# A change to a kernel

A Trainium2 kernel in raw Bass. Each change is traced through the code before it is run; then its result is given, and at the end why.

## The inputs

From the reference program:

~~~python
kernel_name = 'mk_cond_resid_d4_seqx_r4_0da226'
~~~

The reference program's inputs, by name, type and shape:

~~~text
x: float32 [2, 1024, 256]
cond_64: float32 [2, 64]
fside_16xSxS_0: float32 [16, 1024, 1024]
mask_BxS_bf1: bool [2, 1024]
mask_BxS_bk0: bool [2, 1024]
L0_cond_g_norm: float32 [256]
L0_cond_Wq: float32 [256, 1024]
L0_cond_Wkv: float32 [256, 128]
L0_cond_q_scale: float32 [64]
L0_cond_k_scale: float32 [64]
L0_cond_null_attn_bias: float32 [16]
L0_cond_w0: float32 [1, 256]
L0_cond_b0: float32 [256]
L0_cond_g0: float32 [256]
L0_cond_w1: float32 [256, 256]
L0_cond_b1: float32 [256]
L0_cond_g1: float32 [256]
L0_cond_w2: float32 [256, 16]
L0_cond_b2: float32 [16]
L0_cond_Wout: float32 [1024, 256]
L0_cond_g_out: float32 [256]
L1_cond_g_in: float32 [256]
L1_cond_null_attn_bias: float32 [16]
L1_cond_Wq: float32 [256, 1024]
L1_cond_Wkv: float32 [256, 128]
L1_cond_Wo: float32 [1024, 256]
L1_cond_g_out: float32 [256]
L2_cond_wt: float32 [8, 256]
L2_cond_wg: float32 [8, 64]
L2_cond_w_gate: float32 [8, 256, 128]
L2_cond_w_up: float32 [8, 256, 128]
L2_cond_w_down: float32 [8, 128, 256]
L2_cond_sw_gate: float32 [256, 256]
L2_cond_sw_up: float32 [256, 256]
L2_cond_sw_down: float32 [256, 256]
L3_cond_wt: float32 [8, 256]
L3_cond_wg: float32 [8, 64]
L3_cond_w_gate: float32 [8, 256, 128]
L3_cond_w_up: float32 [8, 256, 128]
L3_cond_w_down: float32 [8, 128, 256]
L3_cond_sw_gate: float32 [256, 256]
L3_cond_sw_up: float32 [256, 256]
L3_cond_sw_down: float32 [256, 256]
~~~

## The kernel

This version passes the check below. Parts that the changes do not touch are left out, as marked.

~~~python
import concourse.bass as bass
from concourse import mybir
from contextlib import ExitStack
F32 = mybir.dt.float32
F16 = mybir.dt.float16
I32 = mybir.dt.int32
U8 = mybir.dt.uint8
ALU = mybir.AluOpType
ACT = mybir.ActivationFunctionType
AX = mybir.AxisListType.X
P = 128
B, S, D = 2, 1024, 256
H, DH = 16, 64
INNER = H * DH
TILES = S // P
KC = D // P
HU = 4
HG = H // HU
UNITS = HG * B
STEPS = 2 * TILES
UW = HU * DH
E, M = 8, 128
SM = 256
G = 64
# ... lines 25 to 27 left out
WS = 256.0
# ... lines 29 to 32 left out
class Plan:
    def __init__(self):
        self.steps = STEPS * UNITS * HU
        self.groups = []
        self.first_group = []
# ... lines 38 to 42 left out
        self.first_group.append(len(self.groups))
    def tile(self, n):
        return (n // (UNITS * HU)) % TILES
    def layer(self, n):
        return n // (UNITS * HU * TILES)
    def unit(self, n):
# ... lines 49 to 54 stand in the diff
    plan = Plan()
    N = plan.steps
    ctx = ExitStack()
    with ctx:
        def sb(name, shape, dt=F32):
            return ctx.enter_context(nc.sbuf_tensor(name, shape, dt))
# ... lines 61 to 69 left out
        wkv = [sb(f"wkv{i}", [P, 2, KC, 2 * DH], F16) for i in range(2)]
        wo = [sb(f"wo{i}", [P, 2, INNER // P, D], F16) for i in range(2)]
        stage = sb("stage", [P, 2, 2048])
        k_a = [sb(f"k_a{i}", [P, B, S], F16) for i in range(2)]
        k_b = [sb(f"k_b{i}", [P, B, S], F16) for i in range(2)]
        v_s = [sb(f"v_s{i}", [P, B * TILES, 2, DH], F16) for i in range(2)]
# ... lines 76 to 81 left out
        xt = sb("xt", [P, 2, 2, B, KC, P], F16)
        xn = sb("xn", [P, B, D])
# ... lines 84 to 86 left out
        k_d = sb("k_d", [P, B, 2 * DH])
        k_sq = sb("k_sq", [P, B, DH])
        k_ss = sb("k_ss", [P, B])
# ... lines 90 to 97 stand in the diff
        d_null = sb("d_null", [P, HU])
        p_null = sb("p_null", [P, HU])
        denom = sb("denom", [P, HU])
        r_den = sb("r_den", [P, HU])
        o_null = sb("o_null", [P, HU, DH])
        o_raw = sb("o_raw", [P, HU, DH])
        o_n = sb("o_n", [P, HU, DH])
        ot_hi = sb("ot_hi", [P, UW], F16)
        ot_lo = sb("ot_lo", [P, UW], F16)
        y_acc = sb("y_acc", [P, B, D])
# ... lines 108 to 110 left out
        y_n = sb("y_n", [P, D])
        y_g = sb("y_g", [P, D])
        ident = sb("ident", [P, P])
        mhalf = sb("mhalf", [P, 16])
        k_scale = sb("k_scale", [P, DH])
# ... lines 116 to 122 stand in the diff
        kn_a = sb("kn_a", [P, 2], F16)
        kn_b = sb("kn_b", [P, 2], F16)
        g_in = [sb(f"g_in{i}", [P, KC]) for i in range(2)]
        g_out = [sb(f"g_out{i}", [P, D]) for i in range(2)]
        mask_words = probs[:, 0, :].bitcast(I32).rearrange("p (l n) -> p l n", l=2)
# ... lines 128 to 142 left out
        wt_n = sb("wt_n", [E, 2, D])
        wg_n = sb("wg_n", [E, 2, G])
        cond_n = sb("cond_n", [B, G])
        wt_s = sb("wt_s", [P, 2, 2, KC, E], F16)
# ... lines 147 to 153 stand in the diff
        gl = [sb(f"gl{i}", [P, CHUNK, E]) for i in range(6)]
        gm = [sb(f"gm{i}", [P, CHUNK]) for i in range(6)]
# ... lines 156 to 168 left out
        off_base, off_size, at = {}, {}, 0
# ... lines 170 to 173 left out
        tp = [pb(f"tp{i}", [P, 512]) for i in range(2)]
        op = pb("op", [P, 512])
        aux = pb("aux", [P, 512])
        def sems(part, names):
            return {name: sem(part + "_" + name) for name in names.split()}
        setup = sems("setup", """mhalf ident rel kn0 place ones penalty big pad nss nrinv nkd nt nka nkb
# ... lines 180 to 187 left out
        job_done = sem("job_done")
# ... lines 189 to 224 left out
        job_end = []
        for jn, (_, ends_, gain, per) in enumerate(jobs):
# ... lines 227 to 238 left out
        def load_job(eng, jn):
            if jn >= 2:
                eng.wait_ge(job_done, job_end[jn - 2])
# ... lines 242 to 244 left out
        def load_bias(eng, g):
            step, hg = g // HG, g % HG
            layer, t = step // TILES, step % TILES
            w = P * (t + 1)
            if g >= 2:
                eng.wait_ge(s["biased"], UNITS // HG * HU * (g - 1))
            if layer == 0:
                if step == 0:
                    eng.wait_ge(table_in[hg], 16)
                src = table[hg * HU:(hg + 1) * HU, :, (TILES - 1 - t) * P + P - 1:TILES * P + P - 1]\
                    .rearrange("h p j -> p h j")
            else:
                src = a["fside_16xSxS_0"][hg * HU:(hg + 1) * HU, t * P:(t + 1) * P, 0:w]\
                    .rearrange("h p j -> p h j")
            eng.dma_start(bias[:, g % 2, :, 0:w], src).then_inc(s_bias[g % 2], 16)
        HEAD_LOADS = 13
# ... lines 261 to 267 stand in the diff
            load_job(sp, 0)
            load_job(sp, 1)
# ... lines 270 to 275 left out
            for hg in range(HG):
                dst = bass.AP(table.tensor, hg * HU * P * (TAB + P), [[P * (TAB + P), HU], [TAB + P + 1, P], [1, TAB]])
                sp.dma_start(dst, tab[hg * HU:(hg + 1) * HU, :].unsqueeze(1).to_broadcast([HU, P, TAB]))\
                    .then_inc(table_in[hg], 16)
# ... lines 280 to 294 left out
        def _(pool):
# ... lines 296 to 320 left out
            def piece(n):
                jn, hi, lo, at_, w, gain, gc = pieces[n]
# ... lines 323 to 329 left out
                gp.tensor_tensor(lo, src, hi, ALU.subtract).then_inc(job_done, 1)
# ... lines 331 to 342 left out
            gp.tensor_scalar(null_r[:, :], null_r[:, :], 1e12, 1.0, ALU.min, ALU.mult).then_inc(setup["nrinv"], 1)
            rel_rstd(0)
            split_to(job_end[1])
            rel_rstd(1)
            split_to(job_end[2])
            for n in range(FIRST, LAST):
# ... lines 349 to 367 stand in the diff
                    if u >= 1:
                        pool.wait_ge(s["ot"], u)
# ... lines 370 to 380 stand in the diff
                    gp.tensor_scalar(q_r[:, :], q_r[:, :], 1e12 / WS, 1.0, ALU.min, ALU.mult).then_inc(s["q_r"], 1)
                g, at_g = divmod(n + 8, 2 * HU)
                if at_g == 0 and TILES * HG <= g < STEPS * HG:
# ... lines 384 to 388 left out
                if k == 3 and 0 <= m < NU:
                    u = m
# ... lines 391 to 396 stand in the diff
                    gp.tensor_tensor(denom[:, :], rows[:, u % 2, :], p_null[:, :], ALU.add).then_inc(s["denom"], 1)
                    if u >= 1:
                        pool.wait_ge(s["o_raw"], u)
                    gp.tensor_tensor(o_null[:, :, :], null_v[:, :].unsqueeze(1).to_broadcast([P, HU, DH]),
                                     p_null[:, :].unsqueeze(2).to_broadcast([P, HU, DH]), ALU.mult)\
                        .then_inc(s["o_null"], 1)
# ... lines 403 to 413 stand in the diff
                        gp.tensor_tensor(x_t, x_t, y_g[:, :], ALU.add).then_inc(s["x_new"], 1)
                if k == 1 and split[0] < job_end[9] and n >= 2 * HU * (2 * (pieces[split[0]][0] - 3) + 1):
                    split_to(split[0] + 1)
            split_to(job_end[9])
            pool.wait_ge(s["biased"], N)
# ... lines 419 to 425 left out
        def _(act):
            ac = nc.scalar
            for i, v in enumerate(("w0", "b0", "g0", "b1", "g1")):
                act.dma_start(rvec[:, i, :], bcast(a["L0_cond_" + v], D)).then_inc(s_in["rel"], 16)
            act.dma_start(k_scale[:, :], bcast(a["L0_cond_k_scale"], DH)).then_inc(s_in["head"], 16)
            act.dma_start(q_scale[:, :], bcast(a["L0_cond_q_scale"], DH)).then_inc(s_in["head"], 16)
            for i, pre in ((0, "L0_cond_"), (1, "L1_cond_")):
                act.dma_start(g_in[i][:, :], a[pre + ("g_norm" if i == 0 else "g_in")].rearrange("(k p) -> p k", p=P),
                              allow_slow_non_contiguous=True).then_inc(s_in["head"], 16)
                act.dma_start(g_out[i][:, :], bcast(a[pre + "g_out"], D)).then_inc(s_in["head"], 16)
# ... lines 436 to 450 left out
            for r in range(2):
                act.wait_ge(setup["z"], r + 1)
                ac.activation(re, rh, ACT.Exp, scale=-1.0).then_inc(setup["exp"], 1)
                for kc in range(KC):
                    act.wait_ge(setup["pt"], KC * r + kc + 1)
                    ac.activation(rht[:, kc, :, :].rearrange("p k n -> p (k n)"), sc[kc][:, :], ACT.Copy)\
                        .then_inc(setup["t"], 1)
            for n in range(FIRST, LAST):
                m, k = divmod(n, HU)
                i = n + 1
                if 0 <= i < N:
# ... lines 462 to 464 left out
                    if i >= 2:
                        act.wait_ge(s["pt"], plan.groups_done(i - 2))
                    if i % HU == 0 and u >= 2:
                        act.wait_ge(s["denom"], u - 1)
# ... lines 469 to 532 stand in the diff
                    if cn >= 2 and kc == 0:
                        act.wait_ge(f["gu"], EB * (cn - 1))
                    ac.activation(mx_hi[:, cn % 2, kc, :], bank[:, :], ACT.Copy).then_inc(f["xt_hi"], 1)
            def gate_exp(cn):
                act.wait_ge(f["shifted"], cn + 1)
                ac.activation(gl[1][:, :, :], gl[0][:, :, :], ACT.Exp).then_inc(f["exp"], 1)
            x_hi(0)
            gate_exp(0)
            for en in range(2 * CHUNKS * EB):
# ... lines 542 to 545 left out
                ac.activation(g_t, sc[en % 2][:, 0:512], ACT.Copy, scale=0.01 / WS).then_inc(f["tenth"], 1)
# ... lines 547 to 549 left out
                ac.activation(h_hi[:, en % 2, :], h_f[:, en % 2, :], ACT.Copy).then_inc(f["h_hi"], 1)
# ... lines 551 to 555 left out
        def _(dve):
# ... lines 557 to 627 left out
            for n in range(FIRST, LAST):
                m, k = divmod(n, HU)
                i = n + 2
                if 0 <= i < N:
# ... lines 632 to 635 left out
                    if i >= 2:
                        dve.wait_ge(s["probs"], i - 1)
# ... lines 638 to 645 left out
                    ve.tensor_tensor_reduce(out=biased[:, i % 2, 0:w], in0=sc[i % 2][:, 0:w],
                                            in1=bias[:, g % 2, i % HU, 0:w], scale=-1.0,
# ... lines 648 to 654 stand in the diff
                                     aux[:, 0:UW].rearrange("p (h d) -> p h d", h=HU),
                                     q_r[:, :].unsqueeze(2).to_broadcast([P, HU, DH]), ALU.mult).then_inc(s["q_nd"], 1)
                for T in range(STEPS):
# ... lines 658 to 664 stand in the diff
                            last = ve.bn_stats(st6[:, bt, :], x[:, tiles[bt], :])
                        link(last)
# ... lines 667 to 684 stand in the diff
                            dve.wait_ge(s["kv_r"], T + 1)
                            for bt in range(B):
                                last = ve.scalar_tensor_tensor(k_d[:, bt, 0:DH], kv_ps[:, bt, 0:DH],
                                                               k_r[:, bt:bt + 1], k_scale[:, :], ALU.mult, ALU.mult)
                            last.then_inc(s["kv_d"], 1)
# ... lines 690 to 707 stand in the diff
                    if u >= 2:
                        dve.wait_ge(s["d_null"], u - 1)
# ... lines 710 to 751 stand in the diff
                        .then_inc(s["q_ss"], 1)
# ... lines 753 to 763 stand in the diff
            def x_lo(cn):
                for kc, bank in enumerate((op, aux)):
                    dve.wait_ge(f["xt_hi"], KC * cn + kc + 1)
                    ve.tensor_tensor(mx_lo[:, cn % 2, kc, :], bank[:, :], mx_hi[:, cn % 2, kc, :], ALU.subtract)\
                        .then_inc(f["xt_lo"], 1)
            def over_e(t_):
                return t_[:, :].unsqueeze(2).to_broadcast([P, CHUNK, E])
            def gate_shift(cn):
# ... lines 772 to 778 left out
                ve.tensor_tensor(gl[0][:, :, :], gl[2][:, :, :], over_e(gm[0]), ALU.subtract).then_inc(f["shifted"], 1)
# ... lines 780 to 840 left out
        def _(pe):
            te = nc.tensor
            def three(out_, l_hi, l_lo, r_hi, r_lo, first, last):
                te.matmul(out_, l_hi, r_hi, start=first, stop=False)
                te.matmul(out_, l_hi, r_lo, start=False, stop=False)
                return te.matmul(out_, l_lo, r_hi, start=False, stop=last)
# ... lines 847 to 853 left out
            for l in range(2):
                for kc in range(KC):
                    at_ = (l * KC + kc) * E
# ... lines 857 to 860 left out
            for l in range(2):
                for b in range(B):
                    at_ = 64 + (l * B + b) * E
                    last = te.matmul(op[:, at_:at_ + E], cond_b[:, b, :], wg_t[:, l, :], start=True, stop=True)
            last.then_inc(setup["lg"], 1)
            for r in range(2):
                pe.wait_ge(setup["h"], r + 1)
                for kc in range(KC):
                    for k in range(TILES):
                        last = te.transpose(sc[kc][:, k * P:(k + 1) * P], rh[:, k, kc * P:(kc + 1) * P], ident[:, :])
                    last.then_inc(setup["pt"], 1)
# ... lines 872 to 888 left out
            def take_aux(*after):
                for sem_, value in free:
                    pe.wait_ge(sem_, value)
                free[:] = after
            def pv(gi):
                n, j0, nb = plan.groups[gi]
# ... lines 895 to 917 stand in the diff
                    if i == 0:
                        pe.wait_ge(setup["penalty"], 2)
                        pe.wait_ge(setup["mm"], 3)
                    if h == 0:
                        pe.wait_ge(s["q_dup"], u + 1)
                        pe.wait_ge(s["q_lo"], u + 1)
                        if u % UNITS == 0:
                            pe.wait_ge(s["k_lo"], u // UNITS + 1)
                    if i >= 2:
                        pe.wait_ge(s["biased"], i - 1)
                    cols = slice(h * P, (h + 1) * P)
                    w = P * (t + 1)
                    for c0 in range(0, w, 512):
                        cw = min(512, w - c0)
                        o_ = sc[i % 2][:, c0:c0 + cw]
                        te.matmul(o_, q_a[:, u % 2, cols], k_a[layer][:, bt, c0:c0 + cw], start=True, stop=False)
# ... lines 934 to 978 stand in the diff
                    pe.wait_ge(s["q_dup"], u + 1)
                    if u == 0:
                        pe.wait_ge(setup["big"], 1)
                    for h in range(HU):
                        cols = slice(h * P, (h + 1) * P)
                        te.matmul(aux[:, h:h + 1], q_a[:, u % 2, cols], kn_a[:, layer:layer + 1], start=True, stop=False)
# ... lines 985 to 1026 stand in the diff
                    take_aux((s["q_nd"], u + 1) if u < U0 else (s["q_na"], u - U0 + 1))
                    if hg == 0:
                        pe.wait_ge(s["xt_lo"], T + 1)
                        if T % TILES == 0:
                            pe.wait_ge(job_done, job_end[3 * layer])
                    for kc in range(KC):
                        cols = slice(hg * UW, (hg + 1) * UW)
                        last = three(aux[:, 0:UW], xt[:, T % 2, 0, bt, kc, :], xt[:, T % 2, 1, bt, kc, :],
# ... lines 1035 to 1040 stand in the diff
                    if cn == 0:
                        for sem_, value in free:
                            pe.wait_ge(sem_, value)
                        pe.wait_ge(s["x_new"], STEPS * B)
                    else:
                        pe.wait_ge(f["xt_lo"], KC * (cn - 1) + kc + 1)
# ... lines 1047 to 1053 left out
                    last.then_inc(f["xt"], 1)
            def logits(cn):
                layer = cn // CHUNKS
                pe.wait_ge(f["xt_lo"], KC * (cn + 1))
                for i_ in range(CHUNK):
                    cols = slice(i_ * P, (i_ + 1) * P)
# ... lines 1060 to 1081 left out
            def down(en):
# ... lines 1083 to 1090 left out
                for i_ in range(CHUNK):
                    if i_ % 2 == 0 and en >= 1:
                        pe.wait_ge(f["y"], CHUNK * (en - 1) + i_ + 2)
                    cols = slice(i_ * P, (i_ + 1) * P)
# ... lines 1095 to 1126 left out
~~~

## The check

Each version is built for the chip and then run in the instruction-level simulator with its race detector on. The run must end, and the outputs must be finite and agree with the reference within bounds. A version can fail by a data race, a semaphore race, a deadlock, NaN or inf, wrong values, a read of memory that it has not written, or a refusal by the build. The simulator fills memory that was never written with NaN and refuses most reads of bytes that still belong to an earlier tile.

## Change 1, to the kernel above

~~~diff
--- before.py
+++ after.py
@@ -49,6 +49,8 @@
         return n // HU
     def of(self, n):
         return range(self.first_group[n], self.first_group[n + 1])
+    def at(self, n):
+        return list(self.of(n)) if 0 <= n < self.steps else []
     def groups_done(self, n):
         return self.first_group[n + 1]
 def model(nc, a, out):
@@ -90,8 +92,8 @@
         k_r = sb("k_r", [P, B])
         biased = sb("biased", [P, 2, S])
         probs = sb("probs", [P, 2, S])
-        p_hi = sb("p_hi", [P, 3, 4 * P], F16)
-        p_lo = sb("p_lo", [P, 3, 4 * P], F16)
+        p_hi = sb("p_hi", [P, 4, 4 * P], F16)
+        p_lo = sb("p_lo", [P, 4, 4 * P], F16)
         neg_null = sb("neg_null", [P, 2, HU])
         neg_max = sb("neg_max", [P, 2, HU])
         rows = sb("rows", [P, 2, HU])
@@ -116,7 +118,7 @@
         q_scale = sb("q_scale", [P, DH])
         null_b = [sb(f"null_b{i}", [P, H]) for i in range(2)]
         null_k = sb("null_k", [P, DH])
-        null_kd = sb("null_kd", [P, 2, 2 * DH])
+        null_kd = p_hi[:, 0, :].bitcast(F32).rearrange("p (l n) -> p l n", l=2)
         null_v = sb("null_v", [P, DH])
         null_sq = sb("null_sq", [P, DH])
         null_r = sb("null_r", [P, 1])
@@ -147,7 +149,7 @@
         wt_f = sb("wt_f", [P, 2, KC, E])
         wg_t = sb("wg_t", [G, 2, E])
         cond_t = sb("cond_t", [G, B])
-        cond_b = sb("cond_b", [G, B, P])
+        cond_b = p_lo[0:G, 0, :].bitcast(F32).rearrange("p (b n) -> p b n", b=B)
         lg_half = sb("lg_half", [P, 2, B, E])
         place = sb("place", [P, E])
         mx_hi, mx_lo = (t_[:, :, :].rearrange("p a (k n) -> p a k n", k=KC) for t_ in (k_a[0], k_b[0]))
@@ -261,7 +263,7 @@
         NU = N // HU
         U0 = NU // 2
         STEP_N = UNITS * HU
-        FIRST, LAST = -16, N + 8
+        FIRST, LAST = -20, N + 8
         block = ctx.enter_context(nc.Block())
         @block.sync
         def _(sp):
@@ -349,19 +351,19 @@
                 m, k = divmod(n, HU)
                 for T in range(STEPS):
                     n0 = T * STEP_N
-                    if n == n0 - 15:
+                    if n == n0 - 18:
                         pool.wait_ge(s["x_st"], T + 1)
                         link(gp.tensor_scalar(rstd[:, :], mv[:, :, 1], EPS, 0.0, ALU.add, ALU.add))
                         gp.tensor_tensor(rstd[:, :], rstd[:, :], mhalf[:, 0:B], ALU.pow).then_inc(s["x_rs"], 1)
-                    if n == n0 - 9 and T < TILES:
+                    if n == n0 - 12 and T < TILES:
                         pool.wait_ge(s["kv_act"], 3 * (T + 1))
                         link(gp.tensor_tensor(k_r[:, :], k_ss[:, :], mhalf[:, 0:B], ALU.pow))
                         gp.tensor_scalar(k_r[:, :], k_r[:, :], 1e12 / WS, 1.0, ALU.min, ALU.mult)\
                             .then_inc(s["kv_r"], 1)
-                    if n == n0 - 7 and T < TILES:
+                    if n == n0 - 10 and T < TILES:
                         pool.wait_ge(s["kv_d"], T + 1)
                         gp.tensor_copy(k_d[:, :, DH:2 * DH], k_d[:, :, 0:DH]).then_inc(s["k_dup"], 1)
-                if k == 0 and 1 <= m <= NU:
+                if k == 1 and 1 <= m <= NU:
                     u = m - 1
                     pool.wait_ge(s["o_raw"], u + 1)
                     pool.wait_ge(s["r_den"], u + 1)
@@ -370,11 +372,11 @@
                     gp.tensor_tensor(o_n[:, :, :], o_raw[:, :, :],
                                      r_den[:, :].unsqueeze(2).to_broadcast([P, HU, DH]), ALU.mult)\
                         .then_inc(s["o_n"], 1)
-                if k == 0 and 0 <= m + 1 < NU:
-                    u = m + 1
+                if k == 3 and 0 <= m + 2 < NU:
+                    u = m + 2
                     pool.wait_ge(s["q_hi"], u + 1)
                     gp.tensor_copy(q_a[0:DH, u % 2, :], q_b[0:DH, u % 2, :]).then_inc(s["q_dup"], 1)
-                if k == 2 and 0 <= m + 2 < U0:
+                if k == 1 and 0 <= m + 2 < U0:
                     u = m + 2
                     pool.wait_ge(s["q_ss"], u + 1)
                     link(gp.tensor_tensor(q_r[:, :], q_ss[:, :], mhalf[:, 0:HU], ALU.pow))
@@ -391,6 +393,8 @@
                     pool.wait_ge(s["probs"], HU * (u + 1))
                     gp.tensor_tensor(d_null[:, :], neg_max[:, u % 2, :], neg_null[:, u % 2, :], ALU.subtract)\
                         .then_inc(s["d_null"], 1)
+                if k == 0 and 1 <= m <= NU:
+                    u = m - 1
                     pool.wait_ge(s["p_null"], u + 1)
                     if u >= 1:
                         pool.wait_ge(s["r_den"], u)
@@ -403,11 +407,11 @@
                 for p_ in range(STEPS * B):
                     T, bt = divmod(p_, B)
                     mu = T * UNITS + (HG - 1) * B + bt
-                    if n == HU * (mu + 1) + 3:
+                    if n == HU * (mu + 2):
                         pool.wait_ge(s["y_st"], p_ + 1)
                         link(gp.tensor_scalar(y_rs[:, :], y_mv[:, 1:2], EPS, 0.0, ALU.add, ALU.add))
                         gp.tensor_tensor(y_rs[:, :], y_rs[:, :], mhalf[:, 0:1], ALU.pow).then_inc(s["y_rs"], 1)
-                    if n == HU * (mu + 2) + 1:
+                    if n == HU * (mu + 2) + 2:
                         pool.wait_ge(s["y_n"], p_ + 1)
                         link(gp.tensor_tensor(y_g[:, :], y_n[:, :], g_out[T // TILES][:, :], ALU.mult))
                         x_t = x[:, bt * TILES + T % TILES, :]
@@ -469,64 +473,69 @@
                     ac.activation(probs[:, i % 2, 0:w], biased[:, i % 2, 0:w], ACT.Exp,
                                   bias=neg_max[:, u % 2, i % HU:i % HU + 1], scale=-1.0,
                                   accum_out=rows[:, u % 2, i % HU:i % HU + 1]).then_inc(s["probs"], 1)
-                for T in range(STEPS):
-                    n0 = T * STEP_N
-                    layer, t = divmod(T, TILES)
-                    if n == n0 - 13:
-                        act.wait_ge(s["xt"], T + 1)
-                        if T >= 2:
-                            act.wait_ge(s["q_proj"], UNITS * (T - 1))
-                        ac.activation(xt[:, T % 2, 0, :, :, :].rearrange("p b c n -> p (b c n)"), aux[:, :], ACT.Copy)\
-                            .then_inc(s["xt_hi"], 1)
-                    if n == n0 - 9:
-                        act.wait_ge(s["kv"], T + 1)
-                        kv_ps = aux[:, 0:B * 2 * DH].rearrange("p (b n) -> p b n", b=B)
-                        if layer == 0:
-                            for bt in range(B):
-                                ac.activation(k_sq[:, bt, :], kv_ps[:, bt, 0:DH], ACT.Square,
-                                              accum_out=k_ss[:, bt:bt + 1]).then_inc(s["kv_act"], 1)
-                        else:
-                            for i_ in range(2):
-                                ac.activation(k_d[:, :, i_ * DH:(i_ + 1) * DH], kv_ps[:, :, 0:DH], ACT.Copy,
-                                              scale=1.0 / WS).then_inc(s["kv_act"], 1)
-                        ac.activation(v_s[layer][:, t::TILES, 0, :], kv_ps[:, :, DH:2 * DH], ACT.Copy, scale=1.0 / WS)\
-                            .then_inc(s["kv_act"], 1)
-                    if n == n0 - 5:
-                        act.wait_ge(s["kt"], T + 1)
-                        ac.activation(k_a[layer][:, :, t * P:(t + 1) * P],
-                                      aux[:, 0:B * P].rearrange("p (b n) -> p b n", b=B), ACT.Copy)\
-                            .then_inc(s["k_hi"], 1)
-                if k == 0 and 0 <= m + 1 < NU:
-                    u = m + 1
+                if k == 3 and 0 <= m + 2 < NU:
+                    u = m + 2
                     act.wait_ge(s["q_t"], u + 1)
                     if u >= 2:
                         act.wait_ge(s["scores"], HU * (u - 1))
                     ac.activation(q_b[0:DH, u % 2, :], aux[0:DH, :], ACT.Copy).then_inc(s["q_hi"], 1)
-                if k == 3 and 0 <= m < NU:
-                    u = m
+                if k == 0 and 1 <= m <= NU:
+                    u = m - 1
                     act.wait_ge(s["d_null"], u + 1)
                     if u >= 1:
                         act.wait_ge(s["o_null"], u)
                     ac.activation(p_null[:, :], d_null[:, :], ACT.Exp).then_inc(s["p_null"], 1)
-                if 0 <= n < N:
-                    for gi in plan.of(n):
-                        nb = plan.groups[gi][2]
-                        act.wait_ge(s["pt"], gi + 1)
-                        if gi >= 3:
-                            act.wait_ge(s["pv"], gi - 2)
-                        ac.activation(p_hi[:, gi % 3, 0:nb * P], tp[gi % 2][:, 0:nb * P], ACT.Copy)\
-                            .then_inc(s["p_hi"], 1)
-                if k == 1 and 0 <= m - 1 < NU:
-                    u = m - 1
-                    act.wait_ge(s["ot"], u + 1)
-                    ac.activation(ot_hi[:, :], aux[:, 0:UW], ACT.Copy).then_inc(s["ot_hi"], 1)
-                if k == 2 and 0 <= m + 2 < NU:
+                if k == 1 and 0 <= m + 2 < NU:
                     u = m + 2
                     act.wait_ge(s["q_proj"], u + 1)
                     if u < U0:
                         ac.activation(q_sq[:, :], aux[:, 0:UW], ACT.Square).then_inc(s["q_sq"], 1)
                     else:
                         ac.activation(q_n[:, :], aux[:, 0:UW], ACT.Copy, scale=DH ** -0.5 / WS).then_inc(s["q_na"], 1)
+                def small():
+                    for T in range(STEPS):
+                        n0 = T * STEP_N
+                        layer, t = divmod(T, TILES)
+                        if n == n0 - 16:
+                            act.wait_ge(s["xt"], T + 1)
+                            if T >= 2:
+                                act.wait_ge(s["q_proj"], UNITS * (T - 1))
+                            ac.activation(xt[:, T % 2, 0, :, :, :].rearrange("p b c n -> p (b c n)"), aux[:, :], ACT.Copy)\
+                                .then_inc(s["xt_hi"], 1)
+                        if n == n0 - 12:
+                            act.wait_ge(s["kv"], T + 1)
+                            kv_ps = aux[:, 0:B * 2 * DH].rearrange("p (b n) -> p b n", b=B)
+                            if layer == 0:
+                                for bt in range(B):
+                                    ac.activation(k_sq[:, bt, :], kv_ps[:, bt, 0:DH], ACT.Square,
+                                                  accum_out=k_ss[:, bt:bt + 1]).then_inc(s["kv_act"], 1)
+                            else:
+                                for i_ in range(2):
+                                    ac.activation(k_d[:, :, i_ * DH:(i_ + 1) * DH], kv_ps[:, :, 0:DH], ACT.Copy,
+                                                  scale=1.0 / WS).then_inc(s["kv_act"], 1)
+                            ac.activation(v_s[layer][:, t::TILES, 0, :], kv_ps[:, :, DH:2 * DH], ACT.Copy, scale=1.0 / WS)\
+                                .then_inc(s["kv_act"], 1)
+                        if n == n0 - 8:
+                            act.wait_ge(s["kt"], T + 1)
+                            ac.activation(k_a[layer][:, :, t * P:(t + 1) * P],
+                                          aux[:, 0:B * P].rearrange("p (b n) -> p b n", b=B), ACT.Copy)\
+                                .then_inc(s["k_hi"], 1)
+                    if k == 2 and 0 <= m - 1 < NU:
+                        u = m - 1
+                        act.wait_ge(s["ot"], u + 1)
+                        ac.activation(ot_hi[:, :], aux[:, 0:UW], ACT.Copy).then_inc(s["ot_hi"], 1)
+                now = plan.at(n)
+                for j in range(max(1, len(now))):
+                    if j < len(now):
+                        gi = now[j]
+                        nb = plan.groups[gi][2]
+                        act.wait_ge(s["pt"], gi + 1)
+                        if gi >= 4:
+                            act.wait_ge(s["pv"], gi - 3)
+                        ac.activation(p_hi[:, gi % 4, 0:nb * P], tp[gi % 2][:, 0:nb * P], ACT.Copy)\
+                            .then_inc(s["p_hi"], 1)
+                    if j == 0:
+                        small()
             def x_hi(cn):
                 for kc, bank in enumerate((op, aux)):
                     act.wait_ge(f["xt"], KC * cn + kc + 1)
@@ -648,7 +657,15 @@
                                             scalar=neg_null[:, u % 2, i % HU:i % HU + 1],
                                             op0=ALU.add, op1=ALU.min,
                                             accum_out=neg_max[:, u % 2, i % HU:i % HU + 1]).then_inc(s["biased"], 1)
-                if k == 3 and 0 <= m + 2 < U0:
+                if k == 1 and 1 <= m <= NU:
+                    u = m - 1
+                    dve.wait_ge(s["denom"], u + 1)
+                    ve.reciprocal(r_den[:, :], denom[:, :]).then_inc(s["r_den"], 1)
+                    dve.wait_ge(s["o_null"], u + 1)
+                    dve.wait_ge(s["pv"], plan.groups_done(n - 2))
+                    ve.tensor_tensor(o_raw[:, :, :], op[:, (u % 2) * UW:(u % 2 + 1) * UW].rearrange("p (h d) -> p h d", h=HU),
+                                     o_null[:, :, :], ALU.add).then_inc(s["o_raw"], 1)
+                if k == 2 and 0 <= m + 2 < U0:
                     u = m + 2
                     dve.wait_ge(s["q_r"], u + 1)
                     ve.tensor_tensor(q_n[:, :].rearrange("p (h d) -> p h d", h=HU),
@@ -658,7 +675,7 @@
                     n0 = T * STEP_N
                     layer, t = divmod(T, TILES)
                     tiles = [bt * TILES + t for bt in range(B)]
-                    if n == n0 - 15:
+                    if n == n0 - 18:
                         if layer == 1:
                             dve.wait_ge(s["x_new"], B * (T - TILES + 1))
                         for bt in range(B):
@@ -667,18 +684,13 @@
                         for bt in range(B):
                             last = ve.bn_aggr(mv[:, bt, :], st6[:, bt, :])
                         last.then_inc(s["x_st"], 1)
-                    if n == n0 - 14:
+                    if n == n0 - 17:
                         dve.wait_ge(s["x_rs"], T + 1)
                         for bt in range(B):
                             last = ve.tensor_scalar(xn[:, bt, :], x[:, tiles[bt], :], mv[:, bt, 0:1],
                                                     rstd[:, bt:bt + 1], ALU.subtract, ALU.mult)
                         last.then_inc(s["xn"], 1)
-                    if n == n0 - 13:
-                        dve.wait_ge(s["xt_hi"], T + 1)
-                        ve.tensor_tensor(xt[:, T % 2, 1, :, :, :].rearrange("p b c n -> p (b c n)"), aux[:, :],
-                                         xt[:, T % 2, 0, :, :, :].rearrange("p b c n -> p (b c n)"), ALU.subtract)\
-                            .then_inc(s["xt_lo"], 1)
-                    if n == n0 - 8:
+                    if n == n0 - 11:
                         kv_ps = aux[:, 0:B * 2 * DH].rearrange("p (b n) -> p b n", b=B)
                         dve.wait_ge(s["kv_act"], 3 * (T + 1))
                         if layer == 0:
@@ -690,18 +702,12 @@
                         ve.scalar_tensor_tensor(v_s[layer][:, t::TILES, 1, :], kv_ps[:, :, DH:2 * DH], 1.0 / WS,
                                                 v_s[layer][:, t::TILES, 0, :], ALU.mult, ALU.subtract)\
                             .then_inc(s["kv_v"], 1)
-                    if n == n0 - 5:
-                        dve.wait_ge(s["k_hi"], T + 1)
-                        cols = slice(t * P, (t + 1) * P)
-                        ve.tensor_tensor(k_b[layer][0:DH, :, cols],
-                                         aux[0:DH, 0:B * P].rearrange("p (b n) -> p b n", b=B),
-                                         k_a[layer][0:DH, :, cols], ALU.subtract).then_inc(s["k_lo"], 1)
-                if k == 0 and 0 <= m + 1 < NU:
-                    u = m + 1
+                if k == 3 and 0 <= m + 2 < NU:
+                    u = m + 2
                     dve.wait_ge(s["q_hi"], u + 1)
                     ve.tensor_tensor(q_a[DH:P, u % 2, :], aux[0:DH, :], q_b[0:DH, u % 2, :], ALU.subtract)\
                         .then_inc(s["q_lo"], 1)
-                if k == 1 and 0 <= m + 1 < NU:
+                if k == 0 and 0 <= m + 1 < NU:
                     u = m + 1
                     hg = (u % UNITS) // B
                     dve.wait_ge(s["q_null"], u + 1)
@@ -710,42 +716,50 @@
                     ve.scalar_tensor_tensor(neg_null[:, u % 2, :], aux[:, 0:HU], -1.0,
                                             null_b[u // U0][:, hg * HU:(hg + 1) * HU], ALU.mult, ALU.subtract)\
                         .then_inc(s["null"], 1)
-                if k == 2 and 0 <= m - 1 < NU:
-                    u = m - 1
-                    bt = u % B
-                    dve.wait_ge(s["y"], u + 1)
-                    if (u % UNITS) // B == 0:
-                        T = u // UNITS
-                        if T >= 1:
-                            dve.wait_ge(s["y_n"], B * (T - 1) + bt + 1)
-                        ve.tensor_scalar(y_acc[:, bt, :], aux[:, 0:D], 1.0 / WS, None, ALU.mult).then_inc(s["y_acc"], 1)
-                    else:
-                        dve.wait_ge(s["y_acc"], u - 1)
-                        ve.scalar_tensor_tensor(y_acc[:, bt, :], aux[:, 0:D], 1.0 / WS, y_acc[:, bt, :],
-                                                ALU.mult, ALU.add).then_inc(s["y_acc"], 1)
-                def o_evict():
-                    u = m - 1
-                    dve.wait_ge(s["denom"], u + 1)
-                    ve.reciprocal(r_den[:, :], denom[:, :]).then_inc(s["r_den"], 1)
-                    dve.wait_ge(s["o_null"], u + 1)
-                    dve.wait_ge(s["pv"], plan.groups_done(n - 1))
-                    ve.tensor_tensor(o_raw[:, :, :], op[:, 0:UW].rearrange("p (h d) -> p h d", h=HU),
-                                     o_null[:, :, :], ALU.add).then_inc(s["o_raw"], 1)
-                if 0 <= n < N:
-                    for gi in plan.of(n):
+                def small():
+                    for T in range(STEPS):
+                        n0 = T * STEP_N
+                        layer, t = divmod(T, TILES)
+                        if n == n0 - 16:
+                            dve.wait_ge(s["xt_hi"], T + 1)
+                            ve.tensor_tensor(xt[:, T % 2, 1, :, :, :].rearrange("p b c n -> p (b c n)"), aux[:, :],
+                                             xt[:, T % 2, 0, :, :, :].rearrange("p b c n -> p (b c n)"), ALU.subtract)\
+                                .then_inc(s["xt_lo"], 1)
+                        if n == n0 - 8:
+                            dve.wait_ge(s["k_hi"], T + 1)
+                            cols = slice(t * P, (t + 1) * P)
+                            ve.tensor_tensor(k_b[layer][0:DH, :, cols],
+                                             aux[0:DH, 0:B * P].rearrange("p (b n) -> p b n", b=B),
+                                             k_a[layer][0:DH, :, cols], ALU.subtract).then_inc(s["k_lo"], 1)
+                    if k == 2 and 0 <= m - 1 < NU:
+                        u = m - 1
+                        dve.wait_ge(s["ot_hi"], u + 1)
+                        ve.tensor_tensor(ot_lo[:, :], aux[:, 0:UW], ot_hi[:, :], ALU.subtract).then_inc(s["ot_lo"], 1)
+                    if k == 3 and 0 <= m - 1 < NU:
+                        u = m - 1
+                        bt = u % B
+                        dve.wait_ge(s["y"], u + 1)
+                        if (u % UNITS) // B == 0:
+                            T = u // UNITS
+                            if T >= 1:
+                                dve.wait_ge(s["y_n"], B * (T - 1) + bt + 1)
+                            ve.tensor_scalar(y_acc[:, bt, :], aux[:, 0:D], 1.0 / WS, None, ALU.mult)\
+                                .then_inc(s["y_acc"], 1)
+                        else:
+                            dve.wait_ge(s["y_acc"], u - 1)
+                            ve.scalar_tensor_tensor(y_acc[:, bt, :], aux[:, 0:D], 1.0 / WS, y_acc[:, bt, :],
+                                                    ALU.mult, ALU.add).then_inc(s["y_acc"], 1)
+                now = plan.at(n)
+                for j in range(max(1, len(now))):
+                    if j < len(now):
+                        gi = now[j]
                         nb = plan.groups[gi][2]
                         dve.wait_ge(s["p_hi"], gi + 1)
-                        ve.tensor_tensor(p_lo[:, gi % 3, 0:nb * P], tp[gi % 2][:, 0:nb * P],
-                                         p_hi[:, gi % 3, 0:nb * P], ALU.subtract).then_inc(s["p_lo"], 1)
-                        if k == 0 and m >= 1 and gi == plan.first_group[n]:
-                            o_evict()
-                elif n == N:
-                    o_evict()
-                if k == 1 and 0 <= m - 1 < NU:
-                    u = m - 1
-                    dve.wait_ge(s["ot_hi"], u + 1)
-                    ve.tensor_tensor(ot_lo[:, :], aux[:, 0:UW], ot_hi[:, :], ALU.subtract).then_inc(s["ot_lo"], 1)
-                if k == 2 and 0 <= m + 2 < U0:
+                        ve.tensor_tensor(p_lo[:, gi % 4, 0:nb * P], tp[gi % 2][:, 0:nb * P],
+                                         p_hi[:, gi % 4, 0:nb * P], ALU.subtract).then_inc(s["p_lo"], 1)
+                    if j == 0:
+                        small()
+                if k == 1 and 0 <= m + 2 < U0:
                     u = m + 2
                     dve.wait_ge(s["q_sq"], u + 1)
                     ve.reduce_sum(q_ss[:, :], q_sq[:, :].rearrange("p (h d) -> p h d", h=HU), AX)\
@@ -753,11 +767,11 @@
                 for p_ in range(STEPS * B):
                     T, bt = divmod(p_, B)
                     mu = T * UNITS + (HG - 1) * B + bt
-                    if n == HU * (mu + 1) + 3:
+                    if n == HU * (mu + 2):
                         dve.wait_ge(s["y_acc"], mu + 1)
                         link(ve.bn_stats(y_st[:, :], y_acc[:, bt, :]))
                         ve.bn_aggr(y_mv[:, :], y_st[:, :]).then_inc(s["y_st"], 1)
-                    if n == HU * (mu + 2):
+                    if n == HU * (mu + 2) + 1:
                         dve.wait_ge(s["y_rs"], p_ + 1)
                         ve.tensor_scalar(y_n[:, :], y_acc[:, bt, :], y_mv[:, 0:1], y_rs[:, 0:1],
                                          ALU.subtract, ALU.mult).then_inc(s["y_n"], 1)
@@ -895,23 +909,24 @@
                 layer, h = plan.layer(n), n % HU
                 bt = plan.unit(n) % B
                 nk = plan.tile(n) + 1
-                if gi == plan.first_group[n] and h == 0 and n > 0:
-                    pe.wait_ge(s["o_raw"], plan.unit(n))
+                u = plan.unit(n)
+                if gi == plan.first_group[n] and h == 0 and u >= 2:
+                    pe.wait_ge(s["o_raw"], u - 1)
                 if gi == plan.first_group[n] and plan.unit(n) % UNITS == 0 and h == 0:
                     pe.wait_ge(s["kv_v"], plan.unit(n) // UNITS + 1)
                 pe.wait_ge(s["p_lo"], gi + 1)
-                o_h = op[:, h * DH:(h + 1) * DH]
+                o_h = op[:, (u % 2) * UW + h * DH:(u % 2) * UW + (h + 1) * DH]
                 for jj in range(nb):
                     j = j0 + jj
                     v_hi = v_s[layer][:, bt * TILES + j, 0, :]
                     v_lo = v_s[layer][:, bt * TILES + j, 1, :]
                     cols = slice(jj * P, (jj + 1) * P)
-                    last = three(o_h, p_hi[:, gi % 3, cols], p_lo[:, gi % 3, cols], v_hi, v_lo,
+                    last = three(o_h, p_hi[:, gi % 4, cols], p_lo[:, gi % 4, cols], v_hi, v_lo,
                                  j == 0, j == nk - 1)
                 last.then_inc(s["pv"], 1)
             for n in range(FIRST, LAST):
                 m, k = divmod(n, HU)
-                i = n + 2
+                i = n + 3
                 if 0 <= i < N:
                     layer, t, u = plan.layer(i), plan.tile(i), plan.unit(i)
                     bt, h = u % B, i % HU
@@ -934,45 +949,15 @@
                         last = te.matmul(o_, q_b[:, u % 2, cols], k_b[layer][:, bt, c0:c0 + cw],
                                          start=False, stop=True)
                     last.then_inc(s["scores"], 1)
-                for T in range(STEPS):
-                    n0 = T * STEP_N
-                    layer, t = divmod(T, TILES)
-                    if n == n0 - 13:
-                        take_aux((s["xt_lo"], T + 1))
-                        pe.wait_ge(s["xn"], T + 1)
-                        for bt in range(B):
-                            for kc in range(KC):
-                                at_ = (bt * KC + kc) * P
-                                last = te.transpose(aux[:, at_:at_ + P], xn[:, bt, kc * P:(kc + 1) * P], ident[:, :])
-                        last.then_inc(s["xt"], 1)
-                    if n == n0 - 9:
-                        take_aux((s["kv_v"], T + 1))
-                        pe.wait_ge(s["xt_lo"], T + 1)
-                        if t == 0:
-                            pe.wait_ge(job_done, job_end[3 * layer + 1])
-                        for bt in range(B):
-                            for kc in range(KC):
-                                last = three(aux[:, bt * 2 * DH:(bt + 1) * 2 * DH],
-                                             xt[:, T % 2, 0, bt, kc, :], xt[:, T % 2, 1, bt, kc, :],
-                                             wkv[layer][:, 0, kc, :], wkv[layer][:, 1, kc, :],
-                                             kc == 0, kc == KC - 1)
-                        last.then_inc(s["kv"], 1)
-                    if n == n0 - 5:
-                        take_aux((s["k_lo"], T + 1))
-                        if layer == 0:
-                            pe.wait_ge(s["k_dup"], T + 1)
-                        for bt in range(B):
-                            last = te.transpose(aux[:, bt * P:(bt + 1) * P], k_d[:, bt, :], ident[:, :])
-                        last.then_inc(s["kt"], 1)
-                if k == 0 and 0 <= m + 1 < NU:
-                    u = m + 1
+                if k == 3 and 0 <= m + 2 < NU:
+                    u = m + 2
                     take_aux((s["q_lo"], u + 1))
                     if u >= U0:
                         pe.wait_ge(s["q_na"], u - U0 + 1)
                     for h in range(HU):
                         last = te.transpose(aux[0:DH, h * P:(h + 1) * P], q_n[:, h * DH:(h + 1) * DH], ident[:, :])
                     last.then_inc(s["q_t"], 1)
-                if k == 1 and 0 <= m + 1 < NU:
+                if k == 0 and 0 <= m + 1 < NU:
                     u = m + 1
                     layer = u // U0
                     take_aux((s["null"], u + 1))
@@ -985,42 +970,7 @@
                         last = te.matmul(aux[:, h:h + 1], q_b[:, u % 2, cols], kn_b[:, layer:layer + 1],
                                          start=False, stop=True)
                     last.then_inc(s["q_null"], 1)
-                if k == 2 and 0 <= m - 1 < NU:
-                    u = m - 1
-                    layer, hg = u // U0, (u % UNITS) // B
-                    take_aux((s["y_acc"], u + 1))
-                    if u % U0 == 0:
-                        pe.wait_ge(job_done, job_end[3 * layer + 2])
-                    for cc in range(UW // P):
-                        rows_ = hg * (UW // P) + cc
-                        last = three(aux[:, 0:D], ot_hi[:, cc * P:(cc + 1) * P], ot_lo[:, cc * P:(cc + 1) * P],
-                                     wo[layer][:, 0, rows_, :], wo[layer][:, 1, rows_, :],
-                                     cc == 0, cc == UW // P - 1)
-                    last.then_inc(s["y"], 1)
-                if 0 <= n < N:
-                    for gi in plan.of(n):
-                        _, j0, nb = plan.groups[gi]
-                        pe.wait_ge(s["probs"], n + 1)
-                        if gi >= 2:
-                            pe.wait_ge(s["p_lo"], gi - 1)
-                        for jj in range(nb):
-                            j = j0 + jj
-                            last = te.transpose(tp[gi % 2][:, jj * P:(jj + 1) * P],
-                                                probs[:, n % 2, j * P:(j + 1) * P], ident[:, :])
-                        last.then_inc(s["pt"], 1)
-                        if gi >= 1:
-                            pv(gi - 1)
-                elif n == N:
-                    pv(len(plan.groups) - 1)
-                if k == 1 and 0 <= m - 1 < NU:
-                    u = m - 1
-                    take_aux((s["ot_lo"], u + 1))
-                    pe.wait_ge(s["o_n"], u + 1)
-                    o_f = o_n[:, :, :].rearrange("p h d -> p (h d)")
-                    for cc in range(UW // P):
-                        last = te.transpose(aux[:, cc * P:(cc + 1) * P], o_f[:, cc * P:(cc + 1) * P], ident[:, :])
-                    last.then_inc(s["ot"], 1)
-                if k == 2 and 0 <= m + 2 < NU:
+                if k == 1 and 0 <= m + 2 < NU:
                     u = m + 2
                     layer = u // U0
                     T, hg, bt = u // UNITS, (u % UNITS) // B, u % B
@@ -1035,6 +985,73 @@
                                      wq[layer][:, 0, kc, cols], wq[layer][:, 1, kc, cols],
                                      kc == 0, kc == KC - 1)
                     last.then_inc(s["q_proj"], 1)
+                def small():
+                    for T in range(STEPS):
+                        n0 = T * STEP_N
+                        layer, t = divmod(T, TILES)
+                        if n == n0 - 16:
+                            take_aux((s["xt_lo"], T + 1))
+                            pe.wait_ge(s["xn"], T + 1)
+                            for bt in range(B):
+                                for kc in range(KC):
+                                    at_ = (bt * KC + kc) * P
+                                    last = te.transpose(aux[:, at_:at_ + P], xn[:, bt, kc * P:(kc + 1) * P], ident[:, :])
+                            last.then_inc(s["xt"], 1)
+                        if n == n0 - 12:
+                            take_aux((s["kv_v"], T + 1))
+                            pe.wait_ge(s["xt_lo"], T + 1)
+                            if t == 0:
+                                pe.wait_ge(job_done, job_end[3 * layer + 1])
+                            for bt in range(B):
+                                for kc in range(KC):
+                                    last = three(aux[:, bt * 2 * DH:(bt + 1) * 2 * DH],
+                                                 xt[:, T % 2, 0, bt, kc, :], xt[:, T % 2, 1, bt, kc, :],
+                                                 wkv[layer][:, 0, kc, :], wkv[layer][:, 1, kc, :],
+                                                 kc == 0, kc == KC - 1)
+                            last.then_inc(s["kv"], 1)
+                        if n == n0 - 8:
+                            take_aux((s["k_lo"], T + 1))
+                            if layer == 0:
+                                pe.wait_ge(s["k_dup"], T + 1)
+                            for bt in range(B):
+                                last = te.transpose(aux[:, bt * P:(bt + 1) * P], k_d[:, bt, :], ident[:, :])
+                            last.then_inc(s["kt"], 1)
+                    if k == 2 and 0 <= m - 1 < NU:
+                        u = m - 1
+                        take_aux((s["ot_lo"], u + 1))
+                        pe.wait_ge(s["o_n"], u + 1)
+                        o_f = o_n[:, :, :].rearrange("p h d -> p (h d)")
+                        for cc in range(UW // P):
+                            last = te.transpose(aux[:, cc * P:(cc + 1) * P], o_f[:, cc * P:(cc + 1) * P], ident[:, :])
+                        last.then_inc(s["ot"], 1)
+                    if k == 3 and 0 <= m - 1 < NU:
+                        u = m - 1
+                        layer, hg = u // U0, (u % UNITS) // B
+                        take_aux((s["y_acc"], u + 1))
+                        if u % U0 == 0:
+                            pe.wait_ge(job_done, job_end[3 * layer + 2])
+                        for cc in range(UW // P):
+                            rows_ = hg * (UW // P) + cc
+                            last = three(aux[:, 0:D], ot_hi[:, cc * P:(cc + 1) * P], ot_lo[:, cc * P:(cc + 1) * P],
+                                         wo[layer][:, 0, rows_, :], wo[layer][:, 1, rows_, :],
+                                         cc == 0, cc == UW // P - 1)
+                        last.then_inc(s["y"], 1)
+                now, before = plan.at(n), plan.at(n - 1)
+                for j in range(max(1, len(now), len(before))):
+                    if j < len(now):
+                        gi = now[j]
+                        _, j0, nb = plan.groups[gi]
+                        pe.wait_ge(s["probs"], n + 1)
+                        if gi >= 2:
+                            pe.wait_ge(s["p_lo"], gi - 1)
+                        for jj in range(nb):
+                            last = te.transpose(tp[gi % 2][:, jj * P:(jj + 1) * P],
+                                                probs[:, n % 2, (j0 + jj) * P:(j0 + jj + 1) * P], ident[:, :])
+                        last.then_inc(s["pt"], 1)
+                    if j < len(before):
+                        pv(before[j])
+                    if j == 0:
+                        small()
             def x_t(cn):
                 ch = cn % CHUNKS
                 for kc, bank in enumerate((op, aux)):
~~~

### Trace

1. The hunks, in order.
- `Plan.at` returns the groups of n, empty outside 0..N-1.
- `p_hi` and `p_lo` go from 3 to 4 slots.
- `null_kd` becomes a view of `p_hi[:, 0, :]`, and `cond_b` of `p_lo[0:G, 0, :]`.
- `FIRST` goes from -16 to -20.
- Pool: per-step jobs move to n0-18, -12, -10; `o_n` to k=1, `q_dup` to k=3 (u=m+2), `q_r` to k=1; `denom` and `o_null` split off to k=0 (u=m-1); the y jobs move one trip later.
- ACT: jobs are retimed, `small()` follows the first `p_hi` copy, slots are `gi % 4`.
- DVE: the `o_raw` eviction moves to k=1, reads half `u % 2` of `op` and waits `groups_done(n - 2)`; the other jobs are retimed.
- PE: `pv` writes half `u % 2` of `op` and waits `o_raw >= u - 1`; scores move to `i = n + 3`; `pv` lags one trip; the `aux` jobs are retimed.

2. Constants. UNITS=8, N=16·8·4=512, NU=128, U0=64, STEP_N=32, UW=256. `op`, `aux`, `tp[i]` are `[P, 512]` fp32, one 2 KiB bank each. The construction of `groups` is left out; the slot width `4 * P` allows at most 4 key tiles per group.

3. Views. A `p_hi` slot holds 512 fp16 = 1024 B = 256 fp32; `l=2` gives [P,2,128], the old `null_kd` shape. `p_lo[0:64, 0, :]` gives [64,2,128], the old `cond_b` shape. Net SBUF growth is +2048 B − 2048 B = 0. Is `cond_b` overwritten early? Its reader `te.matmul(op[...], cond_b[:, b, :], ...)` precedes every loop transpose on PE, and the first `p_lo` write follows `p_hi >= 1`, which follows `pt >= 1`. The readers of `null_kd` are left out.

4. Are the `aux` jobs in one order on producer and consumers? PE order per trip: k=0 `q_null`(m+1), then xt, kv or kt (n0-16, -12, -8 are all k=0); k=1 `q_proj`(m+2); k=2 `ot`(m-1); k=3 `q_t`(m+2), then `y`(m-1). The DVE releases are `null`, then `xt_lo`/`k_lo` in k=0, `kv_v` at n0-11, `q_nd` then `ot_lo` in k=2, `q_lo` then `y_acc` in k=3. The order matches. At n0-11 (T >= 1) PE `q_proj` waits `kv_v`, which needs ACT `kv_act` from n0-12 and, in layer 0, Pool `kv_r` from n0-12, which needs that `kv_act`; all lie earlier.

5. Scores three ahead: a cycle? PE trip n waits `biased >= n+2`, made in DVE trip n-1 (i=n+1), after `probs >= n`, made in ACT trip n-2. DVE trip n-1 starts after `p_lo` of step n-2, fed by PE trip n-2. For h=0 the scores of u=m+1 issue at n=4m+1; `q_dup` and `q_lo` for that u come from trip 4m-1. `k_lo` comes at n0-8, before the scores at n0-3. `neg_null` of u is written in DVE trip 4u-4 and first read in trip 4u-2. No cycle closes here.

6. The q slots. ACT writes `q_b[u % 2]` in trip 4u-5 after `scores >= 4(u-1)`; the last score of u-2 is i=4u-5, issued at the top of PE trip 4u-8. That is earlier than PE `q_t`(u) in trip 4u-5, which ACT also awaits. `q_proj`(u=8T) at n0-7 follows `xt_lo` at n0-16.

7. Softmax tail. Pool `d_null`(u) at 4u+3, ACT `p_null` at 4u+4, Pool `denom` and `o_null` at 4u+4, DVE `o_raw` at 4u+5, Pool `o_n` at 4u+5, PE `ot` at 4u+6. The eviction waits `groups_done(4u+3)`, issued by PE in trip 4u+4, which needs DVE work only of trips up to 4u+4. For u=127 the eviction falls at n=513 and the last `y_g` at 4·129+2=518, below LAST=520. The `neg_max` reuse is guarded by `dve.wait_ge(s["d_null"], u - 1)`, and `rows` by `denom >= u - 1`.

8. Four p slots. ACT waits `pv >= gi - 3` before writing slot `gi % 4`, that is pv of gi-4 done. With two groups per step, trip n holds g0, g1; g0-4 belongs to step n-2, issued in PE trip n-1. The wait is met without a cycle, and `p_lo` follows through `p_hi >= gi+1`. `tp` reuse keeps `p_lo >= gi - 1`.

9. Accumulation bits in `op`. pv calls stay in group order: `before[0]`, `before[1]`, then the next step. Only `aux`, `tp` and `sc` writes fall between them, so no two groups are open in the `op` bank together. A start by unit u+1 clears bits, not data, so the finished half of u keeps its values.

10. Is the DVE read of `op` ordered against PE writes to the same bank? Take u=0.
- DVE trip n=5 (m=1, k=1) runs `ve.tensor_tensor(o_raw, op[:, 0:256], o_null, add)` after `pv >= groups_done(3)`.
- PE trip 5 has `before = plan.at(4)`, step 4, unit 1, h=0, and calls `pv`, writing `op[:, 256:320]`.
- The guard is `if ... h == 0 and u >= 2: pe.wait_ge(s["o_raw"], u - 1)`. With u=1 there is no wait. Before the change this point waited `o_raw >= 1`.
- Do the other PE waits ahead of that matmul imply the eviction? They are `biased >= 7` (i=7-1=6, DVE trip 4), `take_aux` on `null` (DVE trip 4), `xt_lo`, `probs >= 6`, `p_lo >= 4` and `p_lo >= 5` (group 4, DVE trip 4). All are DVE trip 4 or earlier. The eviction is in trip 5.
- Does DVE wait for that matmul? Its waits are `denom`, `o_null` and `pv >= groups_done(3)`, which excludes step 4.
So the PE write and the DVE read are unordered. The columns differ, but both lie in the single 2 KiB bank of `op`, on all 128 partitions. The Trainium skill, "PSUM — Partial Sum Buffer", states that two engines on one bank and quadrant collide even on disjoint columns, and that guarding must go by bank, not address.

11. Middle and last trips. For u=40, DVE reads half 0 at n=165 while PE trip 165 writes unit 41 into half 1 after `o_raw >= 40`, which covers only the eviction of u=39. For u=126 the pattern repeats at n=509. The byte-level reuse of one half is ordered by `o_raw >= u - 1`; the bank is not.

12. Remaining places. `y_acc` is made at 4mu+7, `y_st` at 4mu+8, `y_n` at +9, `y_g` at +10, in order. For T=0 the earliest jobs at -18 lie inside FIRST=-20. Layer 1 `x_new` is produced long before n0-18.

13. Weighing. The semaphore chains close without a cycle, the shapes and space hold, and the values in `op` are byte-ordered. One fault stands on every unit from u=0: the DVE read of one half of `op` and the PE write of the other half share a bank with nothing between them. The forecast is a data race as a PSUM bank conflict on `op`, first met at n=5.

Verdict before the run: it fails with a data race (chance of passing: 14 in 100).

### Result

The version failed with a data race.

~~~text
PsumBankConflict: PSUM bank conflict (core 0): PE WRITE(op) and the earlier DVE READ(op) both use PSUM bank 6, partitions 0-31, and nothing orders them: the earlier instruction is DVE instruction #132 and engine PE is only synchronized with DVE instructions through #128.
Prior Instruction I-9302 : DVE TensorTensor wait:S[attn_pv]>=4 out=[dt.float32@o_raw_set:[[256, 128], [1, 256]]] in=[dt.float32@op_set:[[512, 128], [1, 256]], dt.float32@o_null_set:[[256, 128], [1, 256]]] op=AluOpType.add  update:S[attn_o_raw]++1
Current Instruction I-17494 :  PE Matmult wait:S[attn_p_lo]>=5 out=[dt.float32@op_set+256:[[512, 128], [1, 64]]] in=[dt.float16@v_s0_set+1024:[[2048, 128], [1, 64]], dt.float16@p_hi_set:[[2048, 128], [1, 128]]] start_tensor_calc=True stop_tensor_calc=False tile_size=(128, 128) tile_position=(0, 0) 
~~~

## Trying a fix

Step 10 found this fault. PE's write of `op` at +256, width 64, is unit 1's first matmul after `attn_p_lo>=5`; DVE #132 evicts unit 0, and PE knows DVE only through #128. Every write by the next unit must wait for the whole-bank eviction, `o_raw >= u`.

~~~diff
--- before.py
+++ after.py
@@ -911,6 +911,6 @@
                 nk = plan.tile(n) + 1
                 u = plan.unit(n)
-                if gi == plan.first_group[n] and h == 0 and u >= 2:
-                    pe.wait_ge(s["o_raw"], u - 1)
+                if gi == plan.first_group[n] and h == 0 and u >= 1:
+                    pe.wait_ge(s["o_raw"], u)
                 if gi == plan.first_group[n] and plan.unit(n) % UNITS == 0 and h == 0:
                     pe.wait_ge(s["kv_v"], plan.unit(n) // UNITS + 1)
~~~

PE cannot open unit u in `op` until unit u-1 has been read, and DVE reads only after that unit's last group, so both directions are ordered. The risk is a cycle: PE trip 4u+1 now waits for DVE trip 4u+1. That eviction comes before DVE's groups of the trip and needs PE, ACT and Pool work only through trip 4u, so none closes. SBUF and PSUM totals stay. A hidden fault in the setup views remains possible. Chance of passing: 87 in 100.

The patched version passed the check.

The run confirms the cure: the patched version, not run on a chip, passes: `o_raw >= u` orders the PE write after the read, the `pv` wait on DVE orders the read after the unit's writes, and no cycle or fault in the setup views showed. It gives up the overlap of one unit's eviction with the next unit's first `pv`. The halves `(u % 2) * UW` stay but no longer buy that overlap; both accesses could return to `op[:, 0:UW]`. The retiming and the four `p_hi` slots remain.

## Why change 1 failed

The deciding rule comes from the Trainium skill, "PSUM — Partial Sum Buffer": two engines on one bank and quadrant collide even on disjoint columns. In the original kernel, `pe.wait_ge(s["o_raw"], plan.unit(n))` ordered the write after the previous eviction. By the same page, a chip would raise `PSUM_COLLISION` and could return wrong data whenever the two overlap in time (not run).

The trace in hindsight. The forecast was right, and step 10 decided it. One detail of step 10 is false: PE trip 5 has no `xt_lo` wait, since its `q_proj` has u=3 and hg=1. The list also omits `q_dup >= 3` and `q_lo >= 3` (i=8, h=0, both made in trip 3), and `probs >= 6` is an ACT increment from trip 4. None of these orders the read, so the conclusion stands. Step 13 is too wide in saying that the fault stands on every unit from u=0. No unit follows u=127. For u=8T-4 with T from 1 to 15, the `q_proj` that PE issues ahead of that `pv` in trip n0-11 waits `kv_v >= T + 1`, which DVE makes after the eviction in its own trip n0-11, so there the read is ordered before the write. Step 3 left the readers of `null_kd` open, as those lines are left out; the patched version keeps both views, and the simulator finds no fault there. Step 10's `p_lo` values assumed one group per early step, a construction left out; the message bears that out and does not print `p_lo >= 4`. Step 11's later repeats were not reached in the failing run.

To carry over. When a change double-buffers a PSUM tensor by column halves and loosens the wait on its reader, count bytes per partition first: two halves of one 2 KiB bank still need the PE write and the DVE read of the other half ordered one way or the other, unless the two touch different 32-partition quadrants.
